# A change to a kernel

A Trainium2 kernel in raw Bass. Each change is traced through the code before it is run; then its result is given, and at the end why.

## The inputs

From the reference program:

~~~python
kernel_name = 'mk_adaln_d1_jaxref_r8_c929d4'
~~~

The reference program's inputs, by name, type and shape:

~~~text
L0_attn_x: float32 [16, 256, 128]
L0_attn_ln1_w: float32 [128]
L0_attn_Wq: float32 [128, 128]
L0_attn_Wk: float32 [128, 128]
L0_attn_Wv: float32 [128, 128]
L0_attn_rel_bias: float32 [32, 16]
L0_attn_scale: float32 [16]
L0_attn_Wo: float32 [128, 128]
L0_attn_ln2_w: float32 [128]
L0_attn_W1: float32 [128, 512]
L0_attn_W2: float32 [512, 128]
L0_ffn_gate_w: float32 [32, 128]
L0_ffn_w1: float32 [32, 128, 96]
L0_ffn_w3: float32 [32, 128, 96]
L0_ffn_w2: float32 [32, 96, 128]
L0_ffn_e_bias: float32 [32]
L0_c: float32 [16, 128]
L0_wmod: float32 [128, 768]
~~~

## The kernel

This version passes the check below. Parts that the changes do not touch are left out, as marked.

~~~python
from contextlib import ExitStack
import numpy as np
import concourse.bass as bass
from concourse import mybir
ALU = mybir.AluOpType
ACT = mybir.ActivationFunctionType
F32 = mybir.dt.float32
BF16 = mybir.dt.bfloat16
I32 = mybir.dt.int32
U32 = mybir.dt.uint32
AX_X = mybir.AxisListType.X
RMAX = bass.bass_isa.ReduceOp.max
P = 128
NB, SEQ, D = 16, 256, 128
TPB = SEQ // P
NT = NB * TPB
H, HD = 16, 8
HID = 512
NBUCKET, MAXDIST = 32, 128
NE, TOPK, INNER = 32, 4, 96
# ... lines 21 to 35 left out
GROUP = 4
NPAIR = NB // 2
S_A, S_B = 0, 2
# ... lines 39 to 50 left out
def build(nc, x, ln1_w, Wq, Wk, Wv, rel_bias, scale, Wo, ln2_w, W1, W2, gate_w, w1, w3, w2, e_bias, c, wmod,
          onehot, out):
    ctx = ExitStack()
    with ctx:
# ... lines 55 to 76 left out
        w2s = sb("w2s", [P, HID // P, D])
# ... lines 78 to 95 left out
        Y = sb("Y", [P, NT, D])
# ... lines 97 to 103 left out
        rstd = sb("rstd", [P, NT])
        st1 = sb("st1", [P, NT])
        st2 = sb("st2", [P, NT])
        XH = sb("XH", [P, TPB, D])
# ... lines 108 to 122 left out
        NARG = 2 * TPB * H + TPB
        arg = sb("arg", [P, NARG])
        rs = sb("rs", [P, NARG])
# ... lines 126 to 131 left out
        YT = sb("YT", [P, H // 4, SEQ])
# ... lines 133 to 136 left out
        YS = [YT[:, 2 * i + 1, :].rearrange("p (t d) -> p t d", t=TPB) for i in range(2)]
        hid = [sb(f"hid{i}", [P, HID // P, SEQ]) for i in range(2)]
        zt = XH
        hid_flat = [hid[i][:, :, :].rearrange("p c t -> p (c t)") for i in range(2)]
# ... lines 141 to 144 left out
        h2_flat = [QKT[:, i * TPB * TOPK * DW:(i + 1) * TPB * TOPK * DW] for i in range(GROUP)]
        ROWS = [f.rearrange("p (t k w) -> p t k w", t=TPB, k=TOPK) for f in h2_flat]
        H2 = [r[:, :, 0, 0:D] for r in ROWS]
# ... lines 148 to 153 left out
        OH = [sb(f"OH{i}", [P, TPB, TOPK, NE], BF16) for i in range(2)]
        OHT = sb("OHT", [P, TPB, TOPK, NE])
        rank = sb("rank", [P, TPB, NE])
        rk = sb("rk", [P, TPB * TOPK])
        wsum = sb("wsum", [P, TPB])
        posi = [sb(f"posi{i}", [P, TPB * TOPK], I32) for i in range(GROUP)]
        mean_g = sb("mean_g", [P, GROUP * TPB])
        rstd_g = sb("rstd_g", [P, GROUP * TPB])
        nmr_g = sb("nmr_g", [P, GROUP * TPB])
        var_g = sb("var_g", [P, GROUP * TPB])
        tg = [sb(f"tg{i}", [P, GROUP * TPB]) for i in range(3)]
        place_no = sb("place_no", [P, NT * TOPK])
# ... lines 166 to 185 left out
        aT = [hid[1][:, 0:2, :].rearrange("p a b -> p (a b)"), YT[:, 2:4, :].rearrange("p a b -> p (a b)")]
        yo = [hid[1][:, 2:4, :].rearrange("p a b -> p (a b)"), YT[:, 0:2, :].rearrange("p a b -> p (a b)")]
        yidx = [sb(f"yidx{i}", [P, XG], I32) for i in range(2)]
        tag = [sb(f"tag{i}", [P, XG, 2]) for i in range(4)]
        G = [f[:, i * TPB * TOPK * D:(i + 1) * TPB * TOPK * D].rearrange("p (t k d) -> p t k d", t=TPB, k=TOPK)
# ... lines 191 to 195 left out
        PS = ctx.enter_context(nc.psum_tensor("PS", [P, 8, 512], F32))
        names = """ld_c ld_wm ident_ready ld_x0 ld_x ld_w ld_v ld_b ld_e pool_c pool_s pool_n
            sc_act sc_dve sc_pe md_pe md_dve wr_mod ld_moda0 ld_moda ld_mod gt_pe gt_dve dr_pe dr_dve wr_dist
            rep_dist0 rep_dist1 rep_dist2 rep_dist3 ld_bias0 ld_bias1 ld_bias2 ld_bias3 bias0
            dve_s flag_ready hm_ready
            xh_ready h_scaled h_ready h_kept xt_done hT_ready qkv_done raw_done sq_done ss_ready rs_done v_ready
            qn_done qkt_done
# ... lines 203 to 212 stand in the diff
        def at(b, *batches):
            return isinstance(b, int) and b in batches
        def bank(b, n=512, m=0):
            return PS[:, b, m:m + n]
# ... lines 217 to 232 stand in the diff
            def __init__(self, eng, name, start=0, alone=False):
                self.eng, self.sem, self.n, self.at, self.alone = eng, s[name], start, 0, alone
            def __call__(self, ins):
# ... lines 236 to 238 left out
            def wait(self):
                self.eng.wait_ge(self.sem, self.at + self.n)
# ... lines 241 to 259 left out
        def mean_var(dve, step, n=NT, mean=mean, var=var, tmp=rstd, st1=st1, st2=st2):
# ... lines 261 to 269 left out
        def load_many(engine, table, at, top, n=8):
            return nc.values_load_multi_w_load_instructions(
                table[:, bass.ds(at, n)], engines=[engine], min_val=0, max_val=top,
                skip_runtime_bounds_check_because="every entry is clamped where the table is made")[1]
        def row_stats(dve, step, src):
            for n in range(NT):
                last = dve.bn_stats(stats[:, n, :], src[:, n, :])
            step(last)
        def tok(buf, b, t=0, n=1):
            return buf[:, bass.ds(b * TPB + t, n), :]
        def tok1(buf, b, t):
            return tok(buf, b, t).rearrange("p a d -> p (a d)")
        @block.sync
        def _(sp):
            sp.dma_start(csb[:, :], c).then_inc(s["ld_c"], 16)
            sp.dma_start(wm, wmod).then_inc(s["ld_wm"], 16)
            sp.dma_start(relb[:, :], rel_bias).then_inc(s["ld_b"], 16)
            sp.dma_start(oneh[:, :], onehot).then_inc(s["ld_b"], 16)
            sp.dma_start(scol[:, :], scale.rearrange("(h a) -> h a", a=1)).then_inc(s["ld_b"], 16)
            sp.dma_start(srep[:, :], scale.rearrange("(h a b) -> h a b", a=1, b=1).to_broadcast([H, HD, 1])
                         ).then_inc(s["ld_b"], 16)
            for dst, src in ((wqkv[:, 0:D], Wq), (wqkv[:, D:2 * D], Wk), (wqkv[:, 2 * D:], Wv),
                             (ln1[:, :], ln1_w.rearrange("(p a) -> p a", a=1)), (gate[:, :], gate_w)):
                sp.dma_start(dst, src).then_inc(s["ld_w"], 16)
            sp.wait_ge(s["md_dve"], 1)
            sp.dma_start(mod_rows, mrow[:, :, :].rearrange("b m d -> b (m d)")).then_inc(s["wr_mod"], 16)
            sp.wait_ge(s["dr_dve"], 2)
            sp.dma_start(dist_row, drow[:, :]).then_inc(s["wr_dist"], 16)
            sp.wait_ge(s["wr_mod"], 16)
            def rows_of_mod(first, n):
                return bass.AP(mod_rows.tensor, first * 6 * D, [[0, P], [6 * D, n], [1, 2 * D]])
            sp.dma_start(moda[:, 0:4, :, :].rearrange("p b m d -> p b (m d)"), rows_of_mod(0, 4)).then_inc(s["ld_moda0"], 16)
            sp.wait_ge(s["wr_dist"], 16)
            def replicate(j):
                sp.dma_start(dist_rep[j::QH, :, :].rearrange("h p l -> p h l"),
                             bass.AP(dist_row.tensor, j * RL, [[0, P], [QH * RL, QH], [1, RL]])
                             ).then_inc(s[f"rep_dist{j}"], 16)
            def skew(j):
                sp.wait_ge(s[f"rep_dist{j}"], 16)
                heads = BIAS[:, 2 * j:2 * j + 2, :].rearrange("p u (i w) -> p (u i) w", w=HW)
                for first, w in ((0, SEQ), (SEQ, P)):
                    src = bass.AP(dist_rep.tensor, j * P * RL + P, [[RL - 1, P], [QH * P * RL, QH], [1, w]])
                    sp.dma_start(heads[:, :, first:first + w], src).then_inc(s[f"ld_bias{j}"], 16)
# ... lines 313 to 318 left out
            sp.dma_start(moda[:, 4:NB, :, :].rearrange("p b m d -> p b (m d)"), rows_of_mod(4, NB - 4)
# ... lines 320 to 322 left out
            for dst, src in (*((wo[g * QH * HD:(g + 1) * QH * HD, :], Wo.rearrange("(c g d) n -> g c d n", c=QH, g=QH)[g])
                               for g in range(QH)),
                             (w1s[:, :], W1), (w2s[:, :, :], W2.rearrange("(c p) d -> p c d", p=P)),
# ... lines 326 to 328 left out
                sp.dma_start(dst, src).then_inc(s["ld_v"], 16)
            sp.wait_ge(s["zero_ready"], 1)
            sp.dma_start(bass.AP(xs.tensor, 0, [[DW, P], [REGION * DW, NE + 1], [1, DW]]),
                         pad_row[:, :].unsqueeze(1).to_broadcast([P, NE + 1, DW])).then_inc(s["zero_done"], 16)
            sp.wait_ge(s["h_ready"], NB)
            sp.dma_start(modb[:, :, :, :].rearrange("p b m d -> p b (m d)"),
                         bass.AP(mod_rows.tensor, 2 * D, [[0, P], [6 * D, NB], [1, 4 * D]])).then_inc(s["ld_mod"], 16)
            sp.wait_ge(s["l_ready"], NB * UNITS + 2)
            w13v = w13.rearrange("p (e g i) -> p e g i", e=NE, g=2)
            sp.dma_start(w13v[:, :, 0, :], w1.rearrange("e d i -> d e i")).then_inc(s["ld_e"], 16)
            sp.dma_start(w13v[:, :, 1, :], w3.rearrange("e d i -> d e i")).then_inc(s["ld_e"], 16)
            sp.wait_ge(s["t_ready"], 1)
            rows_of = treg[0:1, 2:4, :].rearrange("p a b -> p (a b)")
            def rows_at(i):
                return load_many(mybir.EngineType.SP, rows_of, i * XG, DUMMY)
            def load_pair(rows, buf):
                for j in range(2 * XG):
# ... lines 346 to 353 stand in the diff
                i = four * 4
                for pair in range(2):
                    rows = rows_at(i + 2 * pair + 4)
                    sp.wait_ge(s["xt_ev"], i + 2 * pair + 2 + 2)
                    load_pair(rows, 2 * pair)
            for par in range(2):
                sp.wait_ge(s[f"yst{par}"], 16 * XG * XSTEPS // 2)
            ysv = ys[0:YROWS, :].rearrange("(b p t k) d -> b p (t k d)", b=NB, t=TPB, p=P)
            for b in range(NB):
                r = b % len(G)
                if b >= len(G):
                    sp.wait_ge(s[f"g_free{r}"], 1)
                sp.dma_start(G[r].rearrange("p t k d -> p (t k d)"), ysv[b]).then_inc(s[f"g_rows{r}"], 16)
        @block.gpsimd
        def _(pool):
# ... lines 369 to 387 left out
            pool.iota(place_no[:, :], [[P * TPB * TOPK, NB], [1, TPB * TOPK]], base=0, channel_multiplier=TPB * TOPK,
# ... lines 389 to 402 left out
            def scale_h(b, par):
                pool.wait_ge(s["xh_ready"], b + 1)
                settle(pool)
                pool.tensor_tensor(HB[par][:, :, :], XH[:, :, :], moda[:, bass.ds(b, 1), 1, :].to_broadcast([P, TPB, D]),
                                   ALU.mult).then_inc(s["h_scaled"], 1)
            def shift_h(b, par):
                pool.wait_ge(s["h_scaled"], b + 1)
                settle(pool)
                pool.tensor_tensor(HB[par][:, :, :], HB[par][:, :, :],
                                   moda[:, bass.ds(b, 1), 0, :].to_broadcast([P, TPB, D]), ALU.add).then_inc(s["h_ready"], 1)
            def keep_h(b, par):
                pool.wait_ge(s["h_ready"], b + 1)
                settle(pool)
                pool.tensor_copy(tok(Y, b, 0, TPB), HB[par][:, :, :]).then_inc(s["h_kept"], 1)
            def h_rows(b, par):
                if b >= 2:
                    pool.wait_ge(s["hT_ready"], b - 1)
# ... lines 420 to 423 left out
            def squares(b, par):
                pool.wait_ge(s["raw_done"], b + 1)
# ... lines 426 to 429 left out
            def norms(b, hb=None, par=None):
                step = Steps(pool, "pool_n", alone=True)
                step.at = (b - 1) * STEPS_N
# ... lines 433 to 440 left out
                step(pool.tensor_scalar(rs[:, :].bitcast(I32), arg[:, :].bitcast(I32), -0.5, float(0x5f3759df),
                                        ALU.mult, ALU.add))
                for i in range(3):
                    step.wait()
                    step(pool.tensor_tensor(nt1[:, :], rs[:, :], rs[:, :], ALU.mult))
# ... lines 446 to 456 left out
                    last = step(pool.tensor_tensor(rs[:, :], rs[:, :], nt1[:, :], ALU.mult))
                step.wait()
                pool.sem_inc(s["rs_done"], 1)
                assert step.n == STEPS_N, step.n
            def values(b, par):
                pool.wait_ge(s["rs_done"], b + 1)
                if not at(b, 0):
                    pool.wait_ge(s["pv_done"], (b - 1) * 4 + 2)
                settle(pool)
                for t in range(TPB):
                    last = pool.tensor_scalar(V[par][:, t, :, 0:HD].rearrange("p (g c) d -> p c g d", c=QH),
                                              RAW[par][:, t, 2 * D:3 * D].rearrange("p (c g d) -> p c g d", c=QH, g=QH),
                                              rs[:, nqk + t:nqk + t + 1], None, ALU.mult)
# ... lines 470 to 476 left out
            def sequence(b, par, left=NB):
# ... lines 478 to 481 left out
                if left >= 2:
                    squares(b + 2, par)
                    if left >= 4:
                        pool.wait_ge(s["hT_ready"], b + 3)
# ... lines 486 to 498 left out
            pool.wait_ge(s["hT_ready"], 2)
# ... lines 500 to 506 left out
            with pool.Fori(0, 5) as two:
                b = two * 2 + 1
                sequence(b, 1)
# ... lines 510 to 516 stand in the diff
                    pool.wait_ge(s["h2_copies"], b + 1)
                    settle(pool)
                    for t in range(TPB):
                        for k in range(TOPK):
# ... lines 521 to 534 stand in the diff
                settle(pool)
                for j in range(XG):
                    pool.indirect_dma_start(
                        out=ys, out_offset=bass.IndirectOffsetOnAxis(ap=yidx[par][:, j:j + 1], axis=0),
                        in_=yo[par][:, j * P:(j + 1) * P], in_offset=None).then_inc(s[f"yst{par}"], 16)
            with pool.Fori(0, XSTEPS // 2) as two:
# ... lines 541 to 543 left out
        def _(act):
            xv = x.rearrange("b (t p) d -> p (b t) d", p=P)
            act.dma_start(X[:, 0:8, :], xv[:, 0:8, :]).then_inc(s["ld_x0"], 16)
            act.sem_inc(s["exp_done"], 2)
# ... lines 548 to 551 left out
            def make_hT(b, par):
                act.wait_ge(s["xt_done"], b + 1)
                if not at(b, 0, 1):
                    act.wait_ge(s["qkv_done"], b - 1)
# ... lines 556 to 558 left out
                last.then_inc(s["hT_ready"], 1)
            def raw(b, par):
                act.wait_ge(s["qkv_done"], b + 1)
                act.activation(RAW[par][:, :, :], PS[:, PRE:PRE + TPB, 0:3 * D], ACT.Copy).then_inc(s["raw_done"], 1)
            def qk_heads(b, par):
# ... lines 564 to 568 left out
                last.then_inc(s["qkt_act"], 1)
# ... lines 570 to 574 left out
            def context(b, half):
                act.wait_ge(s["pv_done"], b * 4 + 2 * half + 2 + 2)
                if half == 0 and not at(b, 0):
# ... lines 578 to 585 left out
            def sequence(b, par, first=False, left=NB):
                exp(b, 0)
                exp(b, 1)
                if not first:
# ... lines 590 to 599 left out
                if not first:
# ... lines 601 to 614 left out
            sequence(0, 0, first=True)
            with act.Fori(0, 5) as two:
# ... lines 617 to 619 left out
            for left in range(4, -1, -1):
                sequence(NB - 1 - left, left % 2 ^ 1, left=left)
            context(NB - 1, 1)
            yn_T(NB - 1)
# ... lines 624 to 630 stand in the diff
                act.activation(mT[n % 2], bank(0, SEQ), ACT.Copy).then_inc(s["m_tev"], 1)
            def relu(b, n):
# ... lines 633 to 641 stand in the diff
                                          scale=rstd_g[:, c_:c_ + 1])
                last.then_inc(s["xn_ready"], 1)
            def routed(b, n):
                act.wait_ge(s["r_t"], b + 1)
                act.activation(H2T[n % 2], bank(4, SEQ), ACT.Copy).then_inc(s["r_tev"], 1)
# ... lines 647 to 675 stand in the diff
                act.wait_ge(s["a_dve"], i + 1)
                act.activation(sg[par].rearrange("p (a b i) -> p a b i", a=2, b=2),
                               PS[:, 2 + 2 * par:4 + 2 * par, 0:4 * INNER]
                               .rearrange("p a (b g i) -> p a b g i", b=2, g=2)[:, :, :, 0, :],
# ... lines 680 to 684 left out
            act.sem_inc(s["at_act"], 2)
# ... lines 686 to 690 left out
            with act.Fori(0, XSTEPS // 4 - 1) as four:
                for n in range(4):
                    step(four * 4 + n, n % 2)
# ... lines 694 to 696 left out
            for b in range(NB):
                act.wait_ge(s["acc_ready"], b + 1)
# ... lines 699 to 702 left out
        def _(pe):
            pe.sem_inc(s["pv_done"], 2)
# ... lines 705 to 716 left out
            def h_T(b, par):
                pe.wait_ge(s["h_ready"], b + 1)
                if not at(b, 0):
                    pe.wait_ge(s["hT_ready"], b)
                if not at(b, 0, 1, 2):
                    pe.wait_ge(s["yt_ready"], 2 * (b - 3) + 1)
                for t in range(TPB):
                    last = pe.transpose(bank(CTX, P, t * P), HB[par][:, t, :], ident[:, :])
                last.then_inc(s["xt_done"], 1)
            def qkv(b, par):
                pe.wait_ge(s["hT_ready"], b + 1)
                if at(b, 1):
                    pe.wait_ge(s["raw_done"], 1)
                elif not at(b, 0):
                    pe.wait_ge(s["qkt_act"], b - 1)
                    pe.wait_ge(s["qkt_dve"], b - 1)
                for t in range(TPB):
                    last = pe.matmul(bank(PRE + t, 3 * D), hT[par][:, t * P:(t + 1) * P], wqkv[:, :], start=True, stop=True)
                last.then_inc(s["qkv_done"], 1)
            def qk_T(b, raws):
                pe.wait_ge(s["qn_done"], b + 1)
                pe.wait_ge(s["raw_done"], raws)
                for qk in range(2):
                    for t in range(TPB):
                        last = pe.transpose(bank(PRE, P, qk * SEQ + t * P), QKN[:, (qk * TPB + t) * P:(qk * TPB + t + 1) * P],
                                            ident[:, :])
# ... lines 743 to 746 left out
            def pair(b, par, j):
                if j == 0:
                    pe.wait_ge(s["qkt_act"], b + 1)
                if j == 2:
                    pe.wait_ge(s["qkt_dve"], b + 1)
                pe.wait_ge(s["l_ready"], b * UNITS + 2 * j + 2)
                for quad in range(QH):
                    r = slice(quad * QH * HD, (quad + 1) * QH * HD)
                    pe.matmul(bank(S_A + quad, SEQ), KT[par][r, 0:P], QM[par][r, j, :], start=True, stop=True)
                for quad in range(QH):
                    r = slice(quad * QH * HD, (quad + 1) * QH * HD)
                    last = pe.matmul(bank(S_A + quad, P, SEQ), KT[par][r, P:SEQ], QM[par][r, j, P:SEQ],
                                     start=True, stop=True)
                    if quad == 1:
                        last.then_inc(s["qk_done"], 1)
                last.then_inc(s["qk_done"], 1)
            def products(b, par, g, h_done=None):
                pe.wait_ge(s["exp_done"], b * UNITS + 2 * g + 2 + 2)
                if g == 0:
                    pe.wait_ge(s["v_ready"], b + 1)
                    pe.wait_ge(s["hT_ready"], h_done)
                    if not at(b, 0):
                        pe.wait_ge(s["yt_ready"], 2 * b - 1)
                if g == 2 and not at(b, 0):
                    pe.wait_ge(s["y_ready"], b)
# ... lines 772 to 783 left out
            def ctx_T(b, heads=None):
                pe.wait_ge(s["yt_ready"], 2 * b + 2)
                if heads is not None:
                    pe.wait_ge(s["qkt_act"], heads)
                    pe.wait_ge(s["qkt_dve"], heads)
# ... lines 789 to 800 left out
                    last = pe.matmul(bank(CTX + 1, P, SEQ + t * P), YNT[:, t * P:(t + 1) * P], wo[:, :], start=True, stop=True)
                last.then_inc(s["o5_done"], 1)
            def sequence(b, par, first=False, left=NB):
                if not first:
                    products(b - 1, 1 - par, 3)
                if left >= 2:
                    qkv(b + 2, par)
                pair(b, par, 1)
                products(b, par, 0, b + 3 if left >= 2 else NB)
                if left >= 1:
                    qk_T(b + 1, b + 3 if left >= 2 else NB)
                pair(b, par, 2)
                products(b, par, 1)
                if not first:
                    ctx_T(b - 1, b + 2 if left >= 1 else NB)
                pair(b, par, 3)
                if not first:
                    yn_T(b - 1)
                if left >= 3:
                    h_T(b + 3, 1 - par)
                if not first:
                    y_out(b - 1)
                if left >= 1:
                    pair(b + 1, 1 - par, 0)
                products(b, par, 2)
            h_T(0, 0)
            qkv(0, 0)
            h_T(1, 1)
            qkv(1, 1)
            h_T(2, 0)
            qk_T(0, 2)
            pair(0, 0, 0)
            sequence(0, 0, first=True)
            pe.wait_ge(s["ld_v"], 16 * 9)
            with pe.Fori(0, 5) as two:
# ... lines 836 to 840 left out
            products(NB - 1, 1, 3)
# ... lines 842 to 846 left out
            def m_transposes(b, n):
                pe.wait_ge(s["ys_staged"], b + 1)
                for t in range(TPB):
                    last = pe.transpose(bank(0, P, t * P), YS[n % 2][:, t, :], ident[:, :])
                last.then_inc(s["m_t"], 1)
            def hidden(b, n):
                pe.wait_ge(s["m_tev"], b + 1)
                for ch in range(HID // P):
                    last = pe.matmul(bank(1 + ch // 2, SEQ, (ch % 2) * SEQ), w1s[:, ch * P:(ch + 1) * P],
                                     mT[n % 2], start=True, stop=True)
# ... lines 857 to 866 stand in the diff
                pe.wait_ge(s["h2_ready"], b + 1)
                for t in range(TPB):
                    last = pe.transpose(bank(4, P, t * P), H2[n][:, t, :], ident[:, :])
                last.then_inc(s["r_t"], 1)
                pe.wait_ge(s["r_tev"], b + 1)
                for t in range(TPB):
                    last = pe.matmul(bank(5, NE, t * NE), H2T[n % 2][:, t * P:(t + 1) * P], gateT[:, :],
                                     start=True, stop=True)
                last.then_inc(s["r_lg"], 1)
            def count(at, left, right, start=False):
                for k in range(TOPK):
                    last = pe.matmul(bank(6, NE, at * NE), left[:, :], right[:, k, :], start=start and k == 0, stop=True,
# ... lines 879 to 883 left out
            def ranks(b, n):
                pe.wait_ge(s["r_mask"], b + 1)
                if not at(b, 0):
                    all_before(n + 1)
                    count(1, rest, OH[(n + 1) % 2][:, 1, :, :])
# ... lines 889 to 915 stand in the diff
            pe.wait_ge(s["tv_ready"], 1)
            for j in range(4):
                last = pe.matmul(PS[0:1, 1, j * P:(j + 1) * P], tv[:, j:j + 1], ident[:, :], start=True, stop=True)
# ... lines 919 to 927 left out
            def rows_T(i, buf, turn):
                pe.wait_ge(s[f"x_rows{buf}"], 16 * XG * (turn + 1))
# ... lines 930 to 932 left out
            def gate_up(i, par, experts):
# ... lines 934 to 936 left out
                for j, e in enumerate(experts):
                    last = pe.matmul(bank(2 + 2 * par + j // 2, 2 * INNER, (j % 2) * 2 * INNER),
                                     xgT[par][:, j * P:(j + 1) * P], w13[:, bass.ds(e * (2 * INNER), 2 * INNER)],
# ... lines 940 to 947 left out
            def down(i, par, experts):
# ... lines 949 to 951 left out
                for j, e in enumerate(experts):
                    last = pe.matmul(bank(6 + par, P, j * P), aT[par][0:INNER, j * P:(j + 1) * P], w2f[:, bass.ds(e * D, D)],
                                     start=True, stop=True)
                last.then_inc(s["y_pe"], 1)
            pe.sem_inc(s["y_pe"], 2)
            def experts(i, n):
                return load_many(mybir.EngineType.PE, e_of, i * XG, NE - 1, n * XG)
            def eight_steps(i, turn, now=None, ahead=None, left=XSTEPS):
                first = now is not None
                if first:
# ... lines 962 to 966 left out
                for n in range(8):
# ... lines 968 to 970 left out
                    if left >= n + 2:
                        rows_T(m + 2, (n + 2) % 4, turn + (n + 2) // 4)
                    a_T(m, par)
                    if not first or n > 0:
# ... lines 975 to 983 left out
            with pe.Fori(1, XSTEPS // 8 - 1) as eight:
# ... lines 985 to 990 left out
            for b in range(NB):
                if summed_on_pe(b):
                    r = b % len(G)
                    pe.wait_ge(s[f"g_rows{r}"], 16 * (b // len(G) + 1))
                    if n >= 4:
                        pe.wait_ge(s["acc_s"], n - 4 + 1)
                    for k in range(TOPK):
                        last = pe.matmul(bank(n % 4, SEQ), ident[:, :], G[r][:, :, k, :], start=(k == 0), stop=(k == TOPK - 1))
                    last.then_inc(s["ks_pe"], 1)
                    if b + len(G) < NB:
                        pe.wait_ge(s["ks_pe"], n + 1)
                        pe.sem_inc(s[f"g_free{r}"], 1)
                    n += 1
        @block.vector
        def _(dve):
            st = Steps(dve, "dve_s")
            dve.sem_inc(s["l_ready"], 2)
            dve.sem_inc(s["z_done"], 1)
            dve.sem_inc(s["xt_ev"], 2)
            dve.sem_inc(s["a_dve"], 2)
            dve.sem_inc(s["y_ev"], 2)
# ... lines 1012 to 1053 left out
            def q_heads(b, par):
                dve.wait_ge(s["qkt_done"], 2 * b + 2)
                dve.tensor_tensor(QM[par][:, 2:QH, 0:SEQ - 1],
                                  bank(PRE + 1, SEQ - 1, 1).unsqueeze(1).to_broadcast([P, QH - 2, SEQ - 1]),
                                  hmask[:, 2:QH].unsqueeze(2).to_broadcast([P, QH - 2, SEQ - 1]), ALU.mult
                                  ).then_inc(s["qkt_dve"], 1)
            def add(b, u):
# ... lines 1061 to 1063 left out
                at = S_A if u % 2 == 0 else S_B
# ... lines 1065 to 1085 left out
            def y_rows(b):
                dve.wait_ge(s["o5_done"], b + 1)
                dve.wait_ge(s["h_kept"], b + 1)
                dve.tensor_tensor(tok(Y, b, 0, TPB), bank(CTX + 1, SEQ, SEQ).rearrange("p (t d) -> p t d", t=TPB),
                                  tok(Y, b, 0, TPB), ALU.add).then_inc(s["y_ready"], 1)
                dve.wait_ge(s["y_ready"], b + 1)
# ... lines 1092 to 1168 left out
            dve.sem_inc(s["hm_ready"], 1)
# ... lines 1170 to 1189 left out
            layer_stats(8, NT - 8)
# ... lines 1191 to 1198 left out
            rsqrt(dve, st, rs[:, :], arg[:, :], nt1[:, :], nt2[:, :])
            st.wait()
            dve.sem_inc(s["rs_done"], 1)
# ... lines 1202 to 1204 left out
            layer_roots(8, NT - 8)
# ... lines 1206 to 1209 left out
            sequence(0, 0, first=True)
            dve.wait_ge(s["ld_v"], 16 * 9)
            dve.tensor_scalar(w1s[:, :], w1s[:, :], ln2[:, 0:1], None, ALU.mult).then_inc(s["w1_scaled"], 1)
            with dve.Fori(0, 5) as two:
# ... lines 1214 to 1220 left out
            dve.wait_ge(s["y_ready"], NB)
# ... lines 1222 to 1227 left out
            rsqrt(dve, st, rstd[:, :], var[:, :], st1[:, :], st2[:, :])
            st.wait()
            dve.wait_ge(s["ld_mod"], 16)
            STEPS_M, STEPS_R, STEPS_G = 4, 11, 17
            def mlp_out(b, n, j):
                step = Steps(dve, "m_s")
# ... lines 1234 to 1241 stand in the diff
                                       ALU.mult))
                step.wait()
                step(dve.tensor_tensor(tok(X, b, 0, TPB), tok(X, b, 0, TPB), zt[:, :, :], ALU.add))
                step.wait()
                settle(dve)
                for t in range(TPB):
                    step(dve.bn_stats(stats[:, j * TPB + t, :], tok1(X, b, t)))
                step.wait()
                assert step.n == STEPS_M, step.n
            def group_stats(g, n):
                step = Steps(dve, "rg_s")
                step.at = g * STEPS_G
# ... lines 1254 to 1259 left out
                dve.scalar_tensor_tensor(nmr_g[:, 0:n], mean_g[:, 0:n], -1.0, rstd_g[:, 0:n], ALU.mult, ALU.mult
                                         ).then_inc(s["ln_ready"], 1)
                assert step.n == STEPS_G, step.n
            def modulated(b, n):
                step = Steps(dve, "h_s")
                step.at = b
                dve.wait_ge(s["xn_ready"], b + 1)
                step(dve.tensor_tensor(H2[n], H2[n], modb[:, bass.ds(b, 1), 2, :].to_broadcast([P, TPB, D]), ALU.mult))
                step.wait()
                dve.tensor_tensor(H2[n], H2[n], modb[:, bass.ds(b, 1), 1, :].to_broadcast([P, TPB, D]),
                                  ALU.add).then_inc(s["h2_ready"], 1)
            ids = nt1[:, 0:TPB * TOPK]
            oht = OHT[:, :, :, :].rearrange("p t k e -> p (t k) e")
            def pick(b, j):
                step = Steps(dve, "rt_s")
                step.at = b * STEPS_R
                dve.wait_ge(s["r_th"], b + 1)
                step(dve.tensor_scalar(score[:, :, :], th[j % 2][:, :, :], 0.5, 0.5, ALU.mult, ALU.add))
                step.wait()
                step(dve.tensor_tensor(sel[:, :, :], score[:, :, :], ebias[:, :].unsqueeze(1).to_broadcast([P, TPB, NE]), ALU.add))
                step.wait()
                settle(dve)
                for t in range(TPB):
                    last = dve.max(top[:, t, :], sel[:, t, :])
                step(last)
                step.wait()
                settle(dve)
                for t in range(TPB):
                    last = dve.max_index(topi[:, t, :], top[:, t, :], sel[:, t, :])
                step(last)
                step.wait()
                step(dve.tensor_copy(ids.rearrange("p (t k) -> p t k", t=TPB), topi[:, :, 0:TOPK]))
                step.wait()
                dve.tensor_tensor(OH[j % 2][:, :, :, :].rearrange("p t k e -> p (t k) e"),
                                  iota_e[:, :].unsqueeze(1).to_broadcast([P, TPB * TOPK, NE]),
                                  ids.unsqueeze(2).to_broadcast([P, TPB * TOPK, NE]), ALU.is_equal
                                  ).then_inc(s["r_mask"], 1)
                dve.wait_ge(s["r_mask"], b + 1)
                step(dve.tensor_tensor(OHT[:, :, :, :], OH[j % 2][:, :, :, :],
                                       score[:, :, :].unsqueeze(2).to_broadcast([P, TPB, TOPK, NE]), ALU.mult))
                step.wait()
                step(dve.tensor_reduce(rk[:, :], oht, AX_X, ALU.add))
                step.wait()
                step(dve.tensor_reduce(wsum[:, :], rk[:, :].rearrange("p (t k) -> p t k", t=TPB), AX_X, ALU.add))
                step.wait()
                step(dve.reciprocal(wsum[:, :], wsum[:, :]))
                step.wait()
                dve.tensor_tensor(ROWS[j][:, :, :, D],
                                  rk[:, :].rearrange("p (t k) -> p t k", t=TPB),
                                  wsum[:, :].unsqueeze(2).to_broadcast([P, TPB, TOPK]), ALU.mult)
                assert step.n == STEPS_R - 2, step.n
            def place(b, j):
                step = Steps(dve, "rt_s", start=STEPS_R - 2)
                step.at = b * STEPS_R
                dve.wait_ge(s["r_rank"], b + 1)
                step(dve.tensor_tensor(OHT[:, :, :, :], OH[j % 2][:, :, :, :],
                                       bank(6, TPB * NE).rearrange("p (t e) -> p t e", t=TPB).unsqueeze(2)
                                       .to_broadcast([P, TPB, TOPK, NE]), ALU.mult))
                step.wait()
                step(dve.tensor_reduce(rk[:, :], oht, AX_X, ALU.add))
                step.wait()
# ... lines 1321 to 1344 stand in the diff
            st.wait()
            st(dve.tensor_scalar(over[:, :], cnt[:, :], -float(P), 0.0, ALU.add, ALU.max))
            st(dve.tensor_scalar(cnti[:, :], cnt[:, :], float(P - 1), None, ALU.add))
# ... lines 1348 to 1386 left out
            def rows_ev(i, par, buf, first=False):
                dve.wait_ge(s["xt_pe"], i + 1)
                if not first:
                    dve.wait_ge(s["y_ev"], i - 4 + 1 + 2)
                dve.tensor_copy(tag[buf][:, :, 0], xg[buf][:, :, D])
                dve.tensor_tensor(tag[buf][:, :, 1], xg[buf][:, :, D + 1], slot_no[:, bass.ds(i * XG, XG)], ALU.min)
# ... lines 1393 to 1400 left out
            def y_evac(i, par, buf, turns=None):
# ... lines 1402 to 1407 left out
                dve.tensor_tensor(yidx[par][:, :], tag[buf][:, :, 1], twice[:, bass.ds(i * XG, XG)], ALU.max
                                  ).then_inc(s["y_ev"], 1)
            def step(i, n, turns, left=XSTEPS):
                if left >= 1:
                    act_mul(i + 1, (n + 1) % 2)
                if left >= 2:
                    rows_ev(i + 2, n % 2, (n + 2) % 4, first=at(i, 0, 1))
                if not at(i, 0):
                    y_evac(i - 1, (n + 1) % 2, (n + 3) % 4, None if at(i, 1, 2) else turns)
            for i in range(2):
                rows_ev(i, i, i, first=True)
# ... lines 1419 to 1421 left out
            with dve.Fori(1, XSTEPS // 4 - 1) as four:
                for n in range(4):
                    step(four * 4 + n, n, four * 2 + (n - 1) // 2)
# ... lines 1425 to 1429 left out
            for b in range(NB):
                r, o = b % len(G), acc[b % 4]
                if summed_on_pe(b):
                    dve.wait_ge(s["ks_pe"], n + 1)
                    dve.tensor_tensor(o, bank(n % 4, SEQ).rearrange("p (t d) -> p t d", t=TPB),
                                      modb[:, b:b + 1, 3, :].to_broadcast([P, TPB, D]), ALU.mult).then_inc(s["acc_s"], 1)
                    n += 1
                    dve.wait_ge(s["acc_s"], n)
                else:
                    g = G[r]
                    dve.wait_ge(s[f"g_rows{r}"], 16 * (b // len(G) + 1))
                    dve.tensor_tensor(g[:, :, 0:2, :], g[:, :, 0:2, :], g[:, :, 2:4, :], ALU.add).then_inc(s["sum_s"], 1)
                    dve.wait_ge(s["sum_s"], 3 * m + 1)
                    dve.tensor_tensor(o, g[:, :, 0, :], g[:, :, 1, :], ALU.add).then_inc(s["sum_s"], 1)
                    dve.wait_ge(s["sum_s"], 3 * m + 2)
                    if b + len(G) < NB:
                        dve.sem_inc(s[f"g_free{r}"], 1)
                    dve.tensor_tensor(o, o, modb[:, b:b + 1, 3, :].to_broadcast([P, TPB, D]), ALU.mult).then_inc(s["sum_s"], 1)
                    m += 1
                    dve.wait_ge(s["sum_s"], 3 * m)
                dve.tensor_tensor(tok(X, b, 0, TPB), tok(X, b, 0, TPB), o, ALU.add).then_inc(s["acc_ready"], 1)
# ... lines 1451 to 1470 left out
~~~

## The check

Each version is built for the chip and then run in the instruction-level simulator with its race detector on. The run must end, and the outputs must be finite and agree with the reference within bounds. A version can fail by a data race, a semaphore race, a deadlock, NaN or inf, wrong values, a read of memory that it has not written, or a refusal by the build. The simulator fills memory that was never written with NaN and refuses most reads of bytes that still belong to an earlier tile.

## Change 1, to the kernel above

~~~diff
--- before.py
+++ after.py
@@ -203,10 +203,10 @@
             qkt_act qkt_dve qk_done l_ready g_max g_in g_dve exp_done pv_done yt_ready o2_done o3_done o4_done
             ynt_ready o5_done y_ready
             c_s ys_staged m_t m_tev m_hid relu_act w1_scaled m_z z_done
-            m_s h_s rt_s rg_s h2_free h2_ready r_t r_tev r_lg r_th r_mask r_rank ln_ready xn_ready  pos_ready
+            m_s h_s rt_s rg_s h2_ready r_t r_tev r_lg r_th r_mask r_rank ln_ready xn_ready  pos_ready
              cnt_pe zero_ready zero_done  x_rows0 x_rows1 x_rows2 x_rows3  tv_pe tv_ready t_ready tw_pe tw_ready
             xt_pe xt_ev gu_pe sg_act a_dve at_pe at_act y_pe y_ev yst0 yst1 settled
-             acc_s sum_s acc_ready ost0 ost1 ost2 ost3 ks_pe scat0 scat1 h2_copies""".split()
+             acc_s sum_s acc_ready ost0 ost1 ost2 ost3 ks_pe scat0 scat1 scat2 scat3 h2_copies""".split()
         names += [f"g_rows{i}" for i in range(len(G))] + [f"g_free{i}" for i in range(len(G))]
         s = {n: sem(n) for n in names}
         block = ctx.enter_context(nc.Block())
@@ -217,16 +217,19 @@
         def pair_of(b, n):
             return [(b, n), (b + 1, n + 1)]
         def all_turns(eng, turn):
-            pairs = [pair_of(2 * k, 2 * (k % 2)) for k in range(NPAIR)] + [[]]
-            turn(pairs[0], [], pairs[1], 0)
-            turn(pairs[1], pairs[0], pairs[2], 1)
-            turn(pairs[2], pairs[1], pairs[3], 2)
+            pairs = [pair_of(2 * k, 2 * (k % 2)) for k in range(NPAIR)]
+            def pair(k):
+                return pairs[k] if 0 <= k < NPAIR else []
+            def one(k):
+                turn(pair(k), pair(k - 1), pair(k - 2), pair(k + 1), k - 1, (k - 1) // 2)
+            for k in range(3):
+                one(k)
             with eng.Fori(0, NPAIR // 2 - 2) as four:
                 b = four * 4
-                turn(pair_of(b + 6, 2), pair_of(b + 4, 0), pair_of(b + 8, 0), four * 2 + 3)
-                turn(pair_of(b + 8, 0), pair_of(b + 6, 2), pair_of(b + 10, 2), four * 2 + 4)
-            turn(pairs[-2], pairs[-3], [], NPAIR - 1)
-            turn([], pairs[-2], [], NPAIR)
+                turn(pair_of(b + 6, 2), pair_of(b + 4, 0), pair_of(b + 2, 2), pair_of(b + 8, 0), four * 2 + 2, four + 1)
+                turn(pair_of(b + 8, 0), pair_of(b + 6, 2), pair_of(b + 4, 0), pair_of(b + 10, 2), four * 2 + 3, four + 1)
+            for k in range(NPAIR - 1, NPAIR + 2):
+                one(k)
         def settle(eng):
             eng.sem_inc(s["settled"], 1)
         class Steps:
@@ -346,8 +349,8 @@
                     sp.dma_start(xg[buf + j // XG][:, j % XG, :],
                                  xs[bass.ds(rows[j], P), :]).then_inc(s[f"x_rows{buf + j // XG}"], 16)
             first, second = rows_at(0), rows_at(2)
-            sp.wait_ge(s["scat0"], 16 * NT * TOPK // 2)
-            sp.wait_ge(s["scat1"], 16 * NT * TOPK // 2)
+            for i in range(GROUP):
+                sp.wait_ge(s[f"scat{i}"], 16 * NT * TOPK // GROUP)
             load_pair(first, 0)
             load_pair(second, 2)
             with sp.Fori(0, XSTEPS // 4 - 1) as four:
@@ -510,7 +513,7 @@
                 sequence(b + 1, 0)
             for left in range(4, -1, -1):
                 sequence(NB - 1 - left, left % 2 ^ 1, left)
-            def scatter(g, first=False):
+            def scatter(g):
                 for j in range(GROUP):
                     b = g * GROUP + j
                     pool.wait_ge(s["pos_ready"], b + 1)
@@ -521,14 +524,9 @@
                             pool.indirect_dma_start(
                                 out=xs, out_offset=bass.IndirectOffsetOnAxis(
                                     ap=posi[j][:, t * TOPK + k:t * TOPK + k + 1], axis=0),
-                                in_=ROWS[j][:, t, k, :], in_offset=None).then_inc(s[f"scat{j % 2}"], 16)
-                    if not first or j > 0:
-                        pool.wait_ge(s[f"scat{(j + 1) % 2}"], (g * GROUP + j + 1) // 2 * (TPB * TOPK * 16))
-                        pool.sem_inc(s["h2_free"], 1)
+                                in_=ROWS[j][:, t, k, :], in_offset=None).then_inc(s[f"scat{j}"], 16)
             pool.wait_ge(s["zero_done"], 16)
-            pool.sem_inc(s["h2_free"], GROUP)
-            scatter(0, first=True)
-            with pool.Fori(1, NB // GROUP) as g:
+            with pool.Fori(0, NB // GROUP) as g:
                 scatter(g)
             def y_rows(i, par):
                 pool.wait_ge(s["y_ev"], i + 1 + 2)
@@ -624,7 +622,7 @@
             def stage(b, n):
                 act.wait_ge(s["y_ready"], b + 1)
                 if not at(b, 0, 1):
-                    act.wait_ge(s["z_done"], b)
+                    act.wait_ge(s["m_t"], b - 1)
                 act.activation(YS[n % 2], tok(Y, b, 0, TPB), ACT.Copy).then_inc(s["ys_staged"], 1)
             def m_evac(b, n):
                 act.wait_ge(s["m_t"], b + 1)
@@ -633,9 +631,10 @@
                 act.wait_ge(s["m_hid"], b + 1)
                 act.activation(hid[n % 2][:, :, :].rearrange("p (a c) t -> p a (c t)", a=2), PS[:, 1:3, :],
                                ACT.Relu).then_inc(s["relu_act"], 1)
-            def normal(b, n, k):
+            def normal(b, n, k, used):
                 act.wait_ge(s["ln_ready"], k + 1)
-                act.wait_ge(s["h2_free"], b + 1)
+                if not at(b, 0, 1, 2, 3):
+                    act.wait_ge(s[f"scat{n}"], used * (16 * TPB * TOPK))
                 for t in range(TPB):
                     c_ = (n % 2) * TPB + t
                     last = act.activation(H2[n][:, t, :], tok1(X, b, t), ACT.Identity, bias=nmr_g[:, c_:c_ + 1],
@@ -647,29 +646,26 @@
                 act.wait_ge(s["r_lg"], b + 1)
                 act.activation(th[n % 2][:, :, :].rearrange("p t e -> p (t e)"), bank(5, TPB * NE),
                                ACT.Tanh, scale=0.5).then_inc(s["r_th"], 1)
+            def copies(b, n):
                 act.activation(ROWS[n][:, :, 1:TOPK, 0:D], H2[n].unsqueeze(2).to_broadcast([P, TPB, TOPK - 1, D]),
                                ACT.Copy)
                 act.activation(ROWS[n][:, :, :, D + 1], place_no[:, bass.ds(b * TPB * TOPK, TPB * TOPK)]
                                .rearrange("p (t k) -> p t k", t=TPB), ACT.Copy).then_inc(s["h2_copies"], 1)
-            def turn(ms, rs, nxt, k):
-                if ms:
-                    relu(*ms[0])
-                if rs:
-                    routed(*rs[1])
-                if ms:
-                    stage(*ms[1])
-                    m_evac(*ms[1])
-                    if nxt:
-                        stage(*nxt[0])
-                    relu(*ms[1])
-                    normal(*ms[0], k)
-                    normal(*ms[1], k)
-                    if nxt:
-                        m_evac(*nxt[0])
-                    routed(*ms[0])
+            def turn(products, rows, places, nxt, k, used):
+                for batch in products:
+                    m_evac(*batch)
+                    relu(*batch)
+                for batch in rows:
+                    normal(*batch, k, used)
+                for batch in nxt:
+                    stage(*batch)
+                for batch in rows:
+                    routed(*batch)
+                for batch in rows:
+                    copies(*batch)
             act.wait_ge(s["o2_done"], NB)
             stage(0, 0)
-            m_evac(0, 0)
+            stage(1, 1)
             all_turns(act, turn)
             def silu(i, par):
                 act.wait_ge(s["gu_pe"], i + 1)
@@ -857,10 +853,11 @@
                 last.then_inc(s["m_hid"], 1)
             def mlp_out(b, n):
                 pe.wait_ge(s["relu_act"], b + 1)
-                pe.wait_ge(s["z_done"], b + 1)
+                if not at(b, 0, 1):
+                    pe.wait_ge(s["z_done"], b)
                 for t in range(TPB):
                     for ch in range(HID // P):
-                        last = pe.matmul(bank(3, P, t * P), hid[n % 2][:, ch, t * P:(t + 1) * P], w2s[:, ch, :],
+                        last = pe.matmul(bank(3 + 4 * (n % 2), P, t * P), hid[n % 2][:, ch, t * P:(t + 1) * P], w2s[:, ch, :],
                                          start=(ch == 0), stop=(ch == HID // P - 1))
                 last.then_inc(s["m_z"], 1)
             def logits(b, n):
@@ -889,27 +886,19 @@
                 count(0, tri, OH[n % 2][:, 0, :, :], start=at(b, 0))
                 count(1, onesb, OH[n % 2][:, 0, :, :])
                 count(1, tri, OH[n % 2][:, 1, :, :]).then_inc(s["r_rank"], 1)
-            def turn(ms, rs, nxt, k):
-                if rs:
-                    logits(*rs[1])
-                if ms:
-                    mlp_out(*ms[0])
-                    m_transposes(*ms[1])
-                if rs:
-                    ranks(*rs[0])
-                if ms:
-                    hidden(*ms[1])
-                    if nxt:
-                        m_transposes(*nxt[0])
-                    mlp_out(*ms[1])
-                if rs:
-                    ranks(*rs[1])
-                if nxt:
-                    hidden(*nxt[0])
-                if ms:
-                    logits(*ms[0])
-            m_transposes(0, 0)
-            hidden(0, 0)
+            def turn(products, rows, places, nxt, k, used):
+                for i in range(2):
+                    if products:
+                        m_transposes(*products[i])
+                        hidden(*products[i])
+                    if places and i == 0:
+                        ranks(*places[0])
+                    if products:
+                        mlp_out(*products[i])
+                if places:
+                    ranks(*places[1])
+                for batch in rows:
+                    logits(*batch)
             all_turns(pe, turn)
             pe.wait_ge(s["pos_ready"], NB)
             all_before(NB - 1).then_inc(s["cnt_pe"], 1)
@@ -1234,8 +1223,8 @@
                 step.at = b * STEPS_M
                 dve.wait_ge(s["m_z"], b + 1)
                 for t in range(TPB):
-                    last = dve.scalar_tensor_tensor(zt[:, t, :], bank(3, P, t * P), rstd[:, bass.ds(b * TPB + t, 1)],
-                                                    YS[n % 2][:, t, :], ALU.mult, ALU.add)
+                    last = dve.scalar_tensor_tensor(zt[:, t, :], bank(3 + 4 * (n % 2), P, t * P), rstd[:, bass.ds(b * TPB + t, 1)],
+                                                    tok1(Y, b, t), ALU.mult, ALU.add)
                 last.then_inc(s["z_done"], 1)
                 dve.wait_ge(s["z_done"], b + 1 + 1)
                 step(dve.tensor_tensor(zt[:, :, :], zt[:, :, :], modb[:, bass.ds(b, 1), 0, :].to_broadcast([P, TPB, D]),
@@ -1321,24 +1310,24 @@
                 dve.scalar_tensor_tensor(posi[j][:, :], ids, float(REGION), rk[:, :], ALU.mult, ALU.add
                                          ).then_inc(s["pos_ready"], 1)
                 assert step.n == STEPS_R, step.n
-            def turn(ms, rs, nxt, k):
-                if rs:
-                    pick(*rs[0])
-                if ms:
-                    mlp_out(*ms[0], 0)
-                if rs:
-                    place(*rs[0])
-                if ms:
-                    mlp_out(*ms[1], 1)
+            def turn(products, rows, places, nxt, k, used):
+                for i in range(2):
+                    if places and i == 0:
+                        pick(*places[0])
+                    if rows:
+                        mlp_out(*rows[i], i)
+                    if places and i == 0:
+                        place(*places[0])
+                if rows:
                     group_stats(k, 2 * TPB)
-                if rs:
-                    pick(*rs[1])
-                if ms:
-                    modulated(*ms[0])
-                if rs:
-                    place(*rs[1])
-                if ms:
-                    modulated(*ms[1])
+                if places:
+                    pick(*places[1])
+                if rows:
+                    modulated(*rows[0])
+                if places:
+                    place(*places[1])
+                if rows:
+                    modulated(*rows[1])
             all_turns(dve, turn)
             dve.wait_ge(s["cnt_pe"], 1)
             st(dve.tensor_copy(cnt[:, :], bank(6, NE)))
~~~

### Trace

1. The hunks in order.
   - Names: `h2_free` goes; `scat2` and `scat3` come.
   - `all_turns`: a turn now takes products pair(k), rows pair(k-1), places pair(k-2), next pair(k+1), `k-1` and `used`.
   - SP: waits on four `scat` semaphores before loading `xs`.
   - Pool: scatters increment `scat{j}`, with no completion wait; one Fori over four groups.
   - ACT: `stage` waits on `m_t`; `normal` waits on `scat{n}`; `copies` is split from `routed`; new turn order; `stage(1,1)` is pulled forward.
   - PE: `mlp_out` uses bank 3 or 7 and waits for `z_done` >= b; new turn order.
   - DVE: `mlp_out` reads bank 3 or 7 and adds `tok1(Y, b, t)` instead of `YS`; new turn order.

2. Indices. NPAIR = 8. Static k = 0, 1, 2 give products 0/1, 2/3, 4/5. The Fori runs twice. With four=0 the products are 6/7 and 8/9, rows 4/5 and 6/7, places 2/3 and 4/5, stats 2 and 3, used 1 and 1. With four=1 the products are 10/11 and 12/13, and the second turn stages 14/15. Then k=7 has products 14/15, rows 12/13, places 10/11; k=8 has rows 14/15; k=9 has places 14/15. Every batch appears once per role, with n = b % 4. Negative k-1 at k=0 meets empty rows.

3. Does `used` match? Rows batch b needs the scatter of b-4 finished. `used` = (k-1)//2 = b//4: batch 4 gives 1, batch 14 gives 3. One batch adds 8 DMAs x 16 = 128 to its `scat{n}`; the wait is `used * (16 * TPB * TOPK)` = 128*used. Batch b's own increments need `h2_copies` >= b+1, issued by ACT after this very wait, so no other increment can fill the count. SP waits 16*128/4 = 512 = 4*128 per semaphore. All are full counts, which is what the Trainium skill's DMA page demands.

4. ROWS and `posi` reuse. `pick(b)` writes ROWS column D and `place(b)` writes `posi[j]`. Before either, DVE ran `modulated(b)`, which waits for `xn_ready` b+1, and ACT issued that after the `scat{n}` wait. Scatter b-4 has therefore read both. Batches 0 to 3 lost the `h2_free` wait; their `ln_ready` follows `m_z`, so PE has left attention, and DVE is past `y_ready` NB, which includes every `h_kept`. Those lines cover the visible users of QKT.

5. `copies(b)` reads H2 after DVE changed it. ACT's `routed(b)` waits for `r_t`, PE issued that after `h2_ready` b+1. Pool waits for both `pos_ready` and `h2_copies` before the scatter. Closed by `pool.wait_ge(s["h2_copies"], b + 1)`.

6. YS and bank 0. `stage(2)` needs `m_t` >= 1, so transpose 0 has read YS[0]; `stage(3)` needs 2. DVE no longer reads YS, so dropping `z_done` there is sound. `m_transposes(1)` is no longer held back by ACT staging after `m_evac(0)`. Can it overwrite bank 0 too early? PE runs `hidden(0)` first, and that waits for `m_tev` >= 1, the evacuation itself. The same holds between turns.

7. Banks 1 and 2, mT, hid. `hidden(b+1)` waits for `m_tev` b+2; ACT runs `relu(b)` before `m_evac(b+1)` and its queue is strict FIFO. `relu(b)` waits for `m_hid` b+1, after PE's `mlp_out(b-2)` in program order, and the skill gives matmuls completion in that order.

8. Banks 3 and 7. `z_done` starts at 1 and stands at b after z of batch b-2, the previous user of the same parity bank. PE batch 2 waits for 2, meaning z(0) done. Middle: batch 8 waits for 8, z(6). PE and DVE both pick `3 + 4 * (n % 2)`. In this phase banks 0 to 6 serve the other uses, so 7 is free. Two halves of one bank accumulate one after another, not interleaved.

9. Bank 7 at its first use. `mlp_out(1)` has no `z_done` wait. In attention, PE writes `bank(CTX + 1, P, SEQ + t * P)` and DVE's `y_rows(15)` reads `bank(CTX + 1, SEQ, SEQ)`. If CTX is 6 (its definition is left out), that is bank 7, columns 256 to 511, while `mlp_out(1)` writes columns 0 to 255. Bytes are disjoint, yet the bank is shared. Is there an order? The printed path to `mlp_out(1)` needs only `y_ready` >= 15, in PE's `products` of batch 15. PE lines 842 to 846 are left out and may hold a wait. In time, `y_rows(15)` starts as soon as `o5_done` reaches 16, while PE must first go through transposes 0, an ACT evacuation, `hidden(0)`, `relu(0)` of 1024 elements per partition (about 1 us), then the same chain for batch 1. An actual overlap is very unlikely; a missing order cannot be excluded.

10. `stage(1,1)` early writes YT[:, 3] after `o2_done` NB. The increment of `o2_done` is left out, though `ctx_T` waits for both `yt_ready` halves before reading, and `stage(0)` already trusted it for its own chunk.

11. Deadlock? Turn k, with k=4: DVE `pick(4)` needs `r_th` 5, from ACT's turn 3. PE does transposes 8 and `hidden(8)` (ACT evacuates first), `ranks(4)` needs that pick, `mlp_out(8)` needs z(6), which DVE does before `place(4)`. `mlp_out(9)` needs z(7), after `place(4)`, whose `r_rank` PE has already given. Then `ranks(5)` needs `pick(5)`, which follows `group_stats` and needs nothing newer. ACT's `normal(6)` needs scatter 2: `pos_ready` 3 comes from DVE turn 3 and `h2_copies` 3 from ACT turn 2. `logits(6)` needs `modulated(6)`, before `place(5)`; `ranks(5)` precedes logits. No cycle appears. The last turns only drain.

12. th, bank 4, bank 5, bank 6. `routed(8)` overwrites th[0], read by `pick(6)`; it waits on logits 8, hence `modulated(8)`, which DVE runs after `pick(6)`. Banks 4 and 5: `logits(b)` waits for `r_tev` b+1, and ACT's tanh of b precedes the next evacuation, which `logits(b+1)` waits for before writing bank 5. Bank 6 and OH: `ranks(b+1)` needs the mask from `pick(b+1)`, issued after `place(b)`.

13. Statistics buffers. `group_stats(k)` rewrites `nmr_g` after the previous turn's `modulated` waited for `xn_ready` of both rows. Step bases (b*4, g*17, b*11, b) advance in unchanged order.

14. Operand legality. The scalar_tensor_tensor has one PSUM input and Y in SBUF, at matching [P, 128] shape. Y holds the same values that `stage` copied, and `y_ready` NB was waited. Dynamic `tok1` slices are already used on DVE with X.

15. Weighing. Counts, slots and orders close. The riskiest new access is the first write of bank 7, beside `y_rows(15)`; printed lines give disjoint columns and a long time gap, and only an unseen line could give an explicit order. For reuse, `pe.wait_ge(s["z_done"], b)` closes it. The forecast is a pass, with a data race on bank 7 as the main alternative.

Verdict before the run: it passes the check (chance of passing: 77 in 100).

### Result

The version failed with a data race.

~~~text
PsumBankConflict: PSUM bank conflict (core 0): PE WRITE(PS) and the earlier DVE READ(PS) both use PSUM bank 7, partitions 0-31, and nothing orders them: the earlier instruction is DVE instruction #431 and engine PE is only synchronized with DVE instructions through #430.
Prior Instruction I-7649 : DVE TensorTensor wait:S[h_kept]>=16 out=[dt.float32@Y_set+3840:[[4096, 128], [1, 256]]] in=[dt.float32@PS_set+3840:[[4096, 128], [1, 256]], dt.float32@Y_set+3840:[[4096, 128], [1, 256]]] op=AluOpType.add  update:S[y_ready]++1
Current Instruction I-3441 :  PE Matmult wait:S[relu_act]>=2 out=[dt.float32@PS_set+3584:[[4096, 128], [1, 128]]] in=[dt.float32@w2s_set:[[512, 128], [1, 128]], dt.float32@hid1_set:[[1024, 128], [1, 128]]] start_tensor_calc=True stop_tensor_calc=False tile_size=(128, 128) tile_position=(0, 0) 
~~~

## Trying a fix

Step 9 found this. DVE #431, waiting `h_kept` >= 16, is `y_rows(15)` reading at 3840 = 7*512 + 256; PE's write at 3584 = 7*512, waiting `relu_act` >= 2, is `mlp_out(1)`, put there by `3 + 4 * (n % 2)`. PE knows DVE only through #430.

~~~diff
--- before.py
+++ after.py
@@ -854,5 +854,7 @@
             def mlp_out(b, n):
                 pe.wait_ge(s["relu_act"], b + 1)
-                if not at(b, 0, 1):
+                if at(b, 1):
+                    pe.wait_ge(s["y_ready"], NB)
+                elif not at(b, 0):
                     pe.wait_ge(s["z_done"], b)
                 for t in range(TPB):
~~~

`y_rows(15)` makes the sixteenth increment of `y_ready`, so the wait for NB orders its read before the first write of bank 7. Its inputs, `o5_done` and `h_kept`, come from attention and need nothing after `mlp_out(1)`, so no cycle arises. Batch 0 stays on bank 3, and later users keep `z_done`. The remaining risk is a second fault hidden by this early stop, likely in scatter or row reuse, though the printed orders there close. Chance of passing: 87 in 100.

The patched version passed the check.

The pass confirms that the `y_ready` wait closes the reported conflict and that nothing hidden behind it fails the check; the patched version was not run on a chip. The patch cures the fault by making the missing order. The wait stands in PE's program, so PE's later work is held behind `y_rows(15)` as well. The try's argument that no cycle arises rests partly on left-out lines, among them the end of PE's attention code at lines 842 to 846; the run, which ended, bears it out.

## Why change 1 failed

The rule is one of bank and partitions, not of bytes: a PE write needs an order after another engine's read in the same bank and quadrant.

In the starting kernel this output went to bank 3, and batch 1 also waited for `z_done` 2, which DVE gives only after `dve.wait_ge(s["y_ready"], NB)`.

By the Trainium skill's PSUM page, a TensorE write and a VectorE read overlapping there raise `PSUM_COLLISION`, even at disjoint columns. Whether the two would overlap in time on a chip was not tested.

The trace in hindsight. Step 9 had the exact pair and left a missing order open, but it weighed the pair by elapsed time: "An actual overlap is very unlikely". The check fails any bank conflict that "nothing orders", so an estimated microsecond could not serve as an order. Step 8's "so 7 is free" was false for the first use, and step 15's "Counts, slots and orders close" was false for the same access: it let disjoint columns and a time gap outweigh the missing wait.

The printed code pointed to the failure. Attention scores start at bank 0 through `S_A + quad`, and `PRE`, `PRE + 1`, `CTX` and `CTX + 1` are used beside them, so bank 7 was likely one of these. The diff removed `pe.wait_ge(s["z_done"], b + 1)`, which at batch 1 had carried DVE's `y_ready` NB wait to PE. Step 8 recounted that semaphore for slot reuse but never listed what else the removed wait had ordered. The patched version puts that order back for batch 1 alone.

To carry over. When a change moves matmul output to another PSUM bank, or weakens a wait before such a write, find a semaphore chain from the last access by another engine to that bank and quadrant before the first write; disjoint columns and estimated time are no order.
